# A change to a kernel

A Trainium2 kernel in raw Bass. Each change is traced through the code before it is run; then its result is given, and at the end why.

## The inputs

The reference program's inputs, by name, type and shape:

~~~text
x: float32 [32, 32, 128]
ctx_1024: float32 [32, 257, 128]
L0_xattn_wq: float32 [128, 128]
L0_xattn_bq: float32 [128]
L0_xattn_wk: float32 [128, 128]
L0_xattn_bk: float32 [128]
L0_xattn_wv: float32 [128, 128]
L0_xattn_bv: float32 [128]
L0_xattn_wo: float32 [128, 128]
L0_xattn_bo: float32 [128]
L0_attn_WA: float32 [128, 128]
L0_attn_WB: float32 [128, 128]
L0_attn_WAf: float32 [128, 128]
L0_attn_WBf: float32 [128, 128]
L0_attn_w1: float32 [1, 128]
L0_attn_w2: float32 [1, 128]
L0_attn_b: float32 [1]
L0_attn_Wc: float32 [1, 128]
L0_ffn_gate_kernel: float32 [128, 8]
L0_ffn_w0: float32 [8, 128, 512]
L0_ffn_w1: float32 [8, 128, 512]
L0_ffn_wo: float32 [8, 512, 128]
~~~

## The kernel

This version passes the check below. Parts that the changes do not touch are left out, as marked.

~~~python
from contextlib import ExitStack
import concourse.bass as bass
from concourse import mybir
F32 = mybir.dt.float32
F32R = mybir.dt.float32r
BF16 = mybir.dt.bfloat16
F16 = mybir.dt.float16
I32 = mybir.dt.int32
U32 = mybir.dt.uint32
ALU = mybir.AluOpType
ACT = mybir.ActivationFunctionType
AX = mybir.AxisListType
B, SQ, D = 32, 32, 128
SKV = 257
KEYS = 256
H, HD = 16, 8
G, J = 4, 4
TOK = B * SQ
NT = TOK // 128
BPT = 128 // SQ
E, F, FC = 8, 512, 4
HALF = TOK // 2
HT = NT // 2
TOPK = 2
SLOT_TILES = (TOPK * TOK + E * 127) // 128
SLOT_BUFS = 6
Y_BUFS = 4
LATE = 2
STORED = SLOT_TILES - LATE
TABLE_ROWS = TOPK * TOK
ROW = D + 2
EPS = 1e-5
Q_SCALE = float(HD) ** -0.5
# ... lines 34 to 40 stand in the diff
def build(nc, x, ctx_keys, ctx_last, weights, mix_back, vectors, rows, gate, w01, wo, out):
    with ExitStack() as stack:
        def sb(name, shape, dt=F32):
            return stack.enter_context(nc.sbuf_tensor(name, shape, dt))
        def sem(name):
            return stack.enter_context(nc.semaphore(name))
        x_tok = sb("x_tok", [128, NT, D])
        x1_tok = sb("x1_tok", [128, NT, D])
        x2_tok = sb("x2_tok", [128, NT, D])
# ... lines 50 to 52 left out
        gate_sb = sb("gate_sb", [128, E])
        last_sb = sb("last_sb", [128, B])
        ident = sb("ident", [128, 128])
# ... lines 56 to 98 left out
        top_at = sb("top_at", [128, NT, 8], U32)
        top_d = sb("top_d", [128, NT])
        pick = sb("pick", [128, TOPK, NT, E])
        chosen = sb("chosen", [128, NT, E], BF16)
        before = sb("before", [128, 128], BF16)
        ones = sb("ones", [128, 128], BF16)
        expert_before = sb("expert_before", [128, E, E])
        tile_starts = sb("tile_starts", [128, E])
        tile_no = sb("tile_no", [128, SLOT_TILES])
        square = sb("square", [128, E, E])
        n_tiles = sb("n_tiles", [128, E])
        first_tile = sb("first_tile", [128, E])
        end_tile = sb("end_tile", [128, E])
        pick_rank = sb("pick_rank", [128, TOPK, NT, E])
        rank_of = sb("rank_of", [128, TOPK, NT])
        rank_at = sb("rank_at", [128, TOPK, NT], U32)
        rank_tile = sb("rank_tile", [128, TOPK, NT], U32)
# ... lines 116 to 126 stand in the diff
        tile_expert_f = sb("tile_expert_f", [1, SLOT_TILES])
        tile_expert = sb("tile_expert", [1, SLOT_TILES], I32)
        rows_tok = sb("rows_tok", [128, NT, TOPK, ROW])
        empty_row = sb("empty_row", [128, ROW])
        w01_sb = sb("w01_sb", [128, E, 2, F])
        wo_sb = sb("wo_sb", [128, E, FC, D])
        table_loader = sb("table_loader", [128, 1])
        slot_sb = [sb(f"slot_sb{n}", [128, ROW]) for n in range(SLOT_BUFS)]
        slot_meta = sb("slot_meta", [128, SLOT_TILES, 2])
        slot_ft = [sb(f"slot_ft{n}", [128, 128]) for n in range(2)]
        silu_sb = [sb(f"silu_sb{n}", [128, F]) for n in range(2)]
        w01_now = [sb(f"w01_now{n}", [128, 2, F]) for n in range(2)]
        hid_ft = [sb(f"hid_ft{n}", [128, FC, 128]) for n in range(2)]
# ... lines 140 to 144 left out
        late_at = [z_ft[:, 0:TOK].rearrange("p (t r) -> p t r", r=128), sb("late_at1", [128, NT, 128])[:]]
# ... lines 146 to 149 left out
        bank = [stack.enter_context(nc.psum_tensor(f"bank{n}", [128, 512], F32)) for n in range(8)]
# ... lines 151 to 154 left out
        x_in = [sem(f"x_in{n}") for n in range(2)]
        w_in, vec_in, row_in, gate_in, last_in = (
            sem(n) for n in ("w_in", "vec_in", "row_in", "gate_in", "last_in"))
        ctx_in = [sem(f"ctx_in{n}") for n in range(CTX_BUFS)]
        expert_in, table_stored = sem("expert_in"), sem("table_stored")
        slot_in = [sem(f"slot_in{n}") for n in range(SLOT_BUFS)]
        y_stored = [sem(f"y_stored{n}") for n in range(Y_BUFS)]
        plane_in = [sem(f"plane_in{n}") for n in range(2 * TOPK)]
        planes_added, sum_ready, out_done = sem("planes_added"), sem("sum_ready"), sem("out_done")
        kv_done, kv_ready, kv_bias_ready, k_last_ready, qbd_ready = (
            sem(n) for n in ("kv_done", "kv_ready", "kv_bias_ready", "k_last_ready", "qbd_ready"))
        scores_done, max_ready, probs_ready, pt_done, pt0_ready, pt1_ready = (
            sem(n) for n in ("scores_done", "max_ready", "probs_ready", "pt_done", "pt0_ready", "pt1_ready"))
        last_kept, pv_done, o_masked_ready, o_half_ready, o_added = (
            sem(n) for n in ("last_kept", "pv_done", "o_masked_ready", "o_half_ready", "o_added"))
        masks_ready, scales_ready, scale_rows_ready, spread_done, spread_read, att_ready = (
            sem(n) for n in ("masks_ready", "scales_ready", "scale_rows_ready", "spread_done", "spread_read", "att_ready"))
        slot_turned, slot_ft_ready, gate_half_done, up_half_done, silu_ready, hid_ready = (
            sem(n) for n in ("slot_turned", "slot_ft_ready", "gate_half_done", "up_half_done",
                             "silu_ready", "hid_ready"))
        meta_kept = sem("meta_kept")
        token_no_ready, zero_ready, planes_cleared, late_at_ready, late_spread = (
            sem(n) for n in ("token_no_ready", "zero_ready", "planes_cleared", "late_at_ready", "late_spread"))
        gate_w_ready, up_w_ready, y_done, y_ready = (
            sem(n) for n in ("gate_w_ready", "up_w_ready", "y_done", "y_ready"))
        pool_step, dve_step = sem("pool_step"), sem("dve_step")
        consts_ready, xbo_ready, blocks_ready = (
            sem(n) for n in ("consts_ready", "xbo_ready", "blocks_ready"))
        ctx_first_in = sem("ctx_first_in")
        head_var, head_shift, late_normed, head_turned, head_ft_ready, head_q_done, head_q_ready = (
            sem(n) for n in ("head_var", "head_shift", "late_normed", "head_turned", "head_ft_ready", "head_q_done", "head_q_ready"))
        head_normed = [sem(f"head_normed{n}") for n in range(2)]
        late_ft_ready, late_q_ready, first_q_ready = sem("late_ft_ready"), sem("late_q_ready"), sem("first_q_ready")
        var_ready = sem("var_ready")
        shift_ready, rstd_ready = sem("shift_ready"), sem("rstd_ready")
        normed, norm_turned, norm_ft_ready, z_ready, edges_ready = (
            [sem(f"{name}{g}") for g in range(len(GROUPS))]
            for name in ("normed", "norm_turned", "norm_ft_ready", "z_ready", "edges_ready"))
        kl_done, kl_ready, wo_done = sem("kl_done"), sem("kl_ready"), sem("wo_done")
        mix_in, mix_ready, vectors_done, mixed_done, gamma_ready, u_x1_ready = (
            sem(n) for n in ("mix_in", "mix_ready", "vectors_done", "mixed_done", "gamma_ready", "u_x1_ready"))
        last_rows_ready = sem("last_rows_ready")
        logits_done, top_ready, top_w_ready, chosen_ready, ranks_done = (
# ... lines 198 to 207 stand in the diff
        def half(n):
            return slice(n * HALF, (n + 1) * HALF)
        def half_tiles(n):
            return slice(n * HT, (n + 1) * HT)
        def group(g):
            return range(*GROUPS[g])
        def group_tiles(g):
            return slice(*GROUPS[g])
        def group_tokens(g):
            return slice(128 * GROUPS[g][0], 128 * GROUPS[g][1])
        def group_batches(g):
            return slice(BPT * GROUPS[g][0], BPT * GROUPS[g][1])
        def group_columns(g):
# ... lines 221 to 227 stand in the diff
            return mixed_bank[g][:, (D + 1) * t:(D + 1) * (t + 1)]
        def y_stores(s):
            return 16 * (s // Y_BUFS + 1)
        def late_step(b):
            i = LATE_TILES[0] + (b - 1) // 2
            if b < 1 or i >= LATE_TILES[1]:
                return None, None
            return ("turn", "queries")[(b - 1) % 2], i
        def slot_loads(s):
            return 16 * (s // SLOT_BUFS + 1)
        @block.sync
        def _(sp):
            sp.dma_start(x_tok[:, 0, :], x[tile(0), :]).then_inc(x_in[0], 16)
            sp.dma_start(vec_sb[:], vectors).then_inc(vec_in, 16)
            sp.dma_start(x_tok[:, 1:NT, :], x[128:TOK, :].rearrange("(t p) d -> p t d", p=128)).then_inc(x_in[1], 16)
# ... lines 243 to 245 left out
            sp.dma_start(row_sb[:], rows.partition_broadcast(128)).then_inc(row_in, 16)
# ... lines 247 to 249 left out
            sp.dma_start(table[TABLE_ROWS:TABLE_ROWS + 1, :], empty_row[0:1, :]).then_inc(table_stored, 16)
            sp.wait_ge(zero_ready, 1)
            sp.dma_start(w01_sb[:, 0, :, :], w01[0]).then_inc(expert_in, 16)
            sp.dma_start(wo_sb[:, 0, :, :], wo[0]).then_inc(expert_in, 16)
            for i in range(1, B // BPT):
# ... lines 255 to 258 left out
                sp.dma_start(w01_sb[:, i, :, :], w01[i]).then_inc(expert_in, 16)
                sp.dma_start(wo_sb[:, i, :, :], wo[i]).then_inc(expert_in, 16)
            for c in range(TOPK):
                sp.dma_start(planes[TOK * c:TOK * (c + 1), :].rearrange("(p t) d -> p t d", t=NT),
                             zero_rows[:].unsqueeze(1).to_broadcast([128, NT, D])).then_inc(planes_cleared, 16)
            for g in range(len(GROUPS)):
                for c in range(TOPK):
# ... lines 266 to 269 left out
                    sp.dma_start(table[TOK * c + tokens.start:TOK * c + tokens.stop, :].rearrange("(t p) r -> p t r", p=128),
                                 rows_tok[:, group_tiles(g), c, :]).then_inc(table_stored, 16)
# ... lines 272 to 284 left out
        def _(pool):
            steps = [0]
            def own(ins):
                steps[0] += 1
                ins.then_inc(pool_step, 1)
                pool.wait_ge(pool_step, steps[0])
            def inverse_roots(nth):
                for g in range(len(GROUPS)):
                    t = group_tiles(g)
                    pool.wait_ge(var_ready, len(GROUPS) * (nth - 1) + g + 1)
                    if g < len(GROUPS) - 1:
                        own(pool.tensor_tensor(rstd[:, t], var_eps[:, t], minus_half[:, t], ALU.pow))
                        pool.tensor_tensor(shift[:, t], minus_mean[:, t], rstd[:, t], ALU.mult).then_inc(shift_ready, 1)
                    else:
                        pool.tensor_tensor(rstd[:, t], var_eps[:, t], minus_half[:, t], ALU.pow).then_inc(rstd_ready, 1)
            def head_inverse_roots(n):
# ... lines 301 to 304 left out
                else:
                    own(pool.tensor_tensor(rstd[:, t], var_eps[:, t], minus_half[:, t], ALU.pow))
                    pool.tensor_tensor(shift[:, t], minus_mean[:, t], rstd[:, t], ALU.mult).then_inc(head_shift, 1)
            def late_normalise(i):
                pool.tensor_scalar(norm_tok[:, i, :], x_tok[:, i, :], mean_var[:, i, 0:1], rstd[:, i:i + 1],
                                   ALU.subtract, ALU.mult).then_inc(late_normed, 1)
            own(pool.memset(minus_half[:], -0.5))
            own(pool.memset(ident[:], 0.0))
            pool.affine_select(out=ident[:], in_=ident[:], compare_op=ALU.not_equal, fill=1.0, base=0,
                               pattern=[[-1, 128]], channel_multiplier=1).then_inc(consts_ready, 1)
            own(pool.memset(head_block[:], 1.0))
            own(pool.affine_select(out=head_block[:], in_=head_block[:], compare_op=ALU.is_ge, fill=0.0,
                                   base=0, pattern=[[-HD, H]], channel_multiplier=1))
            pool.affine_select(out=head_block[:], in_=head_block[:], compare_op=ALU.is_ge, fill=0.0,
                               base=HD - 1, pattern=[[HD, H]], channel_multiplier=-1).then_inc(blocks_ready, 1)
            head_inverse_roots(0)
            head_inverse_roots(1)
            def expert_constants():
                own(pool.memset(head_rows[:], 1.0))
                own(pool.affine_select(out=head_rows[:], in_=head_rows[:], compare_op=ALU.is_ge, fill=0.0,
                                       base=0, pattern=[[-SQ, J], [0, HD]], channel_multiplier=1))
                pool.affine_select(out=head_rows[:], in_=head_rows[:], compare_op=ALU.is_ge, fill=0.0,
                                   base=SQ - 1, pattern=[[SQ, J], [0, HD]], channel_multiplier=-1).then_inc(blocks_ready, 1)
                pool.iota(expert_no[:], [[1, E]], base=0, channel_multiplier=0,
                          allow_small_or_imprecise_dtypes=True).then_inc(consts_ready, 1)
                pool.memset(zero_rows[:], 0.0).then_inc(zero_ready, 1)
                own(pool.memset(empty_row[:], 0.0))
                pool.memset(empty_row[:, D + 1:ROW], float(TOPK * TOK)).then_inc(empty_ready, 1)
                pool.iota(rows_tok[:, :, :, D + 1], [[1, NT], [TOK, TOPK]], base=0, channel_multiplier=NT,
                          allow_small_or_imprecise_dtypes=True).then_inc(consts_ready, 1)
                pool.iota(token_no[:], [[1, NT], [NT, 128]], base=0, channel_multiplier=0,
                          allow_small_or_imprecise_dtypes=True).then_inc(token_no_ready, 1)
                pool.iota(tile_starts[:], [[128, E]], base=0, channel_multiplier=0,
                          allow_small_or_imprecise_dtypes=True).then_inc(consts_ready, 1)
                pool.iota(tile_no[:], [[1, SLOT_TILES]], base=0, channel_multiplier=0,
# ... lines 340 to 347 stand in the diff
                own(pool.memset(before[:], 1.0))
                own(pool.memset(expert_before[:], 1.0))
                pool.affine_select(out=before[:], in_=before[:], compare_op=ALU.is_gt, fill=0.0, base=0,
                                   pattern=[[1, 128]], channel_multiplier=-1).then_inc(consts_ready, 1)
                pool.affine_select(out=expert_before[:], in_=expert_before[:], compare_op=ALU.is_gt, fill=0.0,
                                   base=0, pattern=[[1, E], [-1, E]], channel_multiplier=0).then_inc(consts_ready, 1)
            def mix_constants(m):
                if m == 0:
                    pool.memset(z_ft[:], 0.0).then_inc(mix_ready, 1)
                    pool.tensor_copy(end_sb[:, 0:D], ident[:])
                    pool.tensor_copy(end_sb[:, D:D + 1], vec_sb[:, V_W2]).then_inc(mix_ready, 1)
                elif m == 1:
                    pool.memset(first_ft[:], 0.0)
                    pool.tensor_tensor(mix_sb[:, 0, 0:D], w_sb[:, W_B], ident[:], ALU.subtract).then_inc(mix_ready, 1)
# ... lines 362 to 364 left out
            def residual(i):
                pool.wait_ge(row_in, 16)
                pool.wait_ge(x_in[min(i, 1)], 16)
                pool.tensor_tensor(x1_tok[:, i, :], x_tok[:, i, :], row_sb[:, 0, :], ALU.add).then_inc(xbo_ready, 1)
# ... lines 369 to 387 left out
            def add_heads(b):
                pool.wait_ge(o_masked_ready, b + 1)
                m, h = o_masked[b % 2], o_half[b % 2]
                pool.tensor_tensor(h[:], m[:, 0:2, :], m[:, 2:4, :], ALU.add).then_inc(o_half_ready, 1)
                pool.wait_ge(o_half_ready, b + 1)
                pool.tensor_tensor(o_ft[:, SQ * b:SQ * (b + 1)], h[:, 0, :], h[:, 1, :], ALU.add).then_inc(o_added, 1)
            def spread_scales(i):
# ... lines 395 to 399 left out
                pool.tensor_tensor(scale_rows[:, 0:parts, :, :, :].rearrange("p s k g q -> p (s k g) q"),
                                   scales[:, 0:parts, :].rearrange("p s n -> p (s n)").unsqueeze(2).to_broadcast(shape),
                                   query_ident[:].unsqueeze(1).to_broadcast(shape), ALU.mult).then_inc(scale_rows_ready, 1)
# ... lines 403 to 430 left out
            for g in range(len(GROUPS)):
                t = group_tiles(g)
                pool.wait_ge(normed[g], 1)
                pool.tensor_tensor(u_x1[:, t, :], norm_tok[:, t, :], x1_tok[:, t, :], ALU.add).then_inc(u_x1_ready, 1)
            inverse_roots(2)
            pool.wait_ge(normed[2], 2)
            for g in range(len(GROUPS)):
                t = group_tiles(g)
                pool.wait_ge(normed[g], 2)
                pool.tensor_copy(rows_tok[:, t, 1, 0:D], rows_tok[:, t, 0, 0:D]).then_inc(twin_ready, 1)
            def gather(s):
# ... lines 442 to 450 stand in the diff
            for s in range(STORED):
                pool.wait_ge(y_ready, s + 1)
                pool.indirect_dma_start(
                    planes, bass.IndirectOffsetOnAxis(y_row[s % Y_BUFS][:], 0), y_sb[s % Y_BUFS][:], None,
                    bounds_check=last_row, oob_is_err=False).then_inc(y_stored[s % Y_BUFS], 16)
                if s + SLOT_BUFS < SLOT_TILES:
                    pool.wait_ge(slot_turned, s + 1)
                    pool.wait_ge(meta_kept, s + 1)
                    gather(s + SLOT_BUFS)
            for n in range(2):
                t = half_tiles(n)
                for c in range(TOPK):
                    pool.wait_ge(plane_in[TOPK * n + c], 16)
                pool.tensor_tensor(planes_sb[1][:, t, :], planes_sb[0][:, t, :], planes_sb[1][:, t, :], ALU.add
                                   ).then_inc(planes_added, 1)
        @block.scalar
        def _(act):
            def normalise(nth, g, src, dst):
                act.wait_ge(shift_ready, 2 * (nth - 1) + g + 1)
                for t in group(g):
                    last = act.activation(dst[:, t, :], src[:, t, :], ACT.Identity, scale=rstd[:, t:t + 1],
                                          bias=shift[:, t:t + 1])
                last.then_inc(normed[g], 1)
            def shifted_features(g):
# ... lines 475 to 477 left out
                act.activation(z_batches(g)[:, :, 1:SQ], u[:, :, 1:SQ], ACT.Copy).then_inc(z_ready[g], 1)
                act.activation(end_ft[:, group_batches(g), SQ - 1:SQ], u[:, :, SQ - 1:SQ], ACT.Copy)
                act.activation(first_ft[:, group_batches(g), 0:1], u[:, :, 0:1], ACT.Copy).then_inc(edges_ready[g], 1)
            def gates(g):
                act.wait_ge(mixed_done, g + 1)
                columns = mixed_bank[g][:, 0:(D + 1) * len(group(g))].rearrange("p (t c) -> p t c", c=D + 1)[:, :, D]
                act.activation(gamma[:, group_tiles(g)], columns, ACT.Sigmoid, bias=vec_sb[:, V_B]).then_inc(gamma_ready, 1)
# ... lines 485 to 493 left out
            def head_normalise(n):
                act.wait_ge(head_shift, n + 1)
                for t in range(*HEAD_GROUPS[n]):
                    last = act.activation(norm_tok[:, t, :], x_tok[:, t, :], ACT.Identity, scale=rstd[:, t:t + 1],
                                          bias=shift[:, t:t + 1])
                last.then_inc(head_normed[n], 1)
            def head_features(n, src):
                act.wait_ge(head_turned, n + 1)
                t = slice(128 * HEAD_GROUPS[n][0], 128 * HEAD_GROUPS[n][1])
                act.activation(norm_ft[:, t], src, ACT.Copy).then_inc(head_ft_ready, 1)
# ... lines 504 to 508 left out
            act.activation(v_last[:], s_bank[0][:, B:2 * B], ACT.Copy).then_inc(kl_ready, 1)
# ... lines 510 to 517 left out
            def turned(b):
                for t in range(2):
# ... lines 520 to 522 left out
                    act.activation(pt_sb[b % 2][:, t, :], pt_bank[t][:], ACT.Copy).then_inc((pt0_ready, pt1_ready)[t], 1)
# ... lines 524 to 537 left out
            gates(1)
            normalise(2, 0, x2_tok, rows_tok[:, :, 0, 0:D])
            gates(2)
            features(0)
            normalise(2, 1, x2_tok, rows_tok[:, :, 0, 0:D])
            features(1)
            for g in range(len(GROUPS)):
                act.wait_ge(top_ready, g + 1)
                for c in range(TOPK):
# ... lines 547 to 579 stand in the diff
                act.wait_ge(gate_half_done, s + 1)
# ... lines 581 to 587 stand in the diff
            def keep_clock_up(products, free_bank):
                for _ in range(products):
                    pe.matmul(free_bank[:], ident[:], w_sb[:, 0:512], start=True, stop=True)
            def turn(nth, g, src, dst):
                pe.wait_ge(normed[g], nth)
                for n, t in enumerate(group(g)):
                    last = pe.transpose(dst[:, tile(n)], src[:, t, :], ident[:])
                last.then_inc(norm_turned[g], 1)
            def keep_warm(products):
                for _ in range(products):
                    pe.matmul(bank[3][:, 0:128], ident[:], ident[:], start=True, stop=True)
            def head_turn(n, dst):
                pe.wait_ge(head_normed[n], 1)
                first = HEAD_GROUPS[n][0]
                for t in range(*HEAD_GROUPS[n]):
                    last = pe.transpose(dst[:, tile(t - first)], norm_tok[:, t, :], ident[:])
                last.then_inc(head_turned, 1)
            def head_queries(n, dst):
                pe.wait_ge(head_ft_ready, n + 1)
                t = slice(128 * HEAD_GROUPS[n][0], 128 * HEAD_GROUPS[n][1])
# ... lines 608 to 622 left out
            def scores(b):
# ... lines 624 to 629 left out
                for g in range(G):
                    if b >= 1:
                        pe.wait_ge(probs_ready, G * (b - 1) + g + 1)
                    rows = slice(SQ * g, SQ * (g + 1))
                    pe.matmul(s_bank[g][:, 0:SKV], qbd_sb[b // BPT % 2][rows, b % BPT, :, :].rearrange("p j q -> p (j q)"),
                              kv_sb[b % KV_BUFS][rows, 0, :], start=True, stop=True).then_inc(scores_done, 1)
# ... lines 636 to 741 left out
            keep_clock_up(1, bank[5])
# ... lines 743 to 749 left out
            mix(2, range(2))
            pe.wait_ge(gate_in, 16)
            rows = rows_tok[:, :, 0, 0:D]
            turn(2, 0, rows, turn2_bank[0])
            keep_clock_up(1, bank[4])
            logits(0)
            keep_clock_up(1, bank[4])
            turn(2, 1, rows, turn2_bank[1])
# ... lines 758 to 788 stand in the diff
                    pe.wait_ge(slot_ft_ready, s)
                pe.transpose(bank[7][:, 0:128], slot_sb[s % SLOT_BUFS][:, 0:D], ident[:]).then_inc(slot_turned, 1)
# ... lines 791 to 801 stand in the diff
                pe.wait_ge(hid_ready, s + 1)
# ... lines 803 to 810 stand in the diff
                pe.wait_ge(late_at_ready, s - STORED + 1)
                pe.wait_ge(y_ready, s + 1)
                for n in range(2):
                    for t in range(HT):
# ... lines 815 to 836 stand in the diff
            spread_late(SLOT_TILES - 1)
        @block.vector
        def _(dve):
            steps = [0]
            def own(ins):
                steps[0] += 1
                ins.then_inc(dve_step, 1)
                dve.wait_ge(dve_step, steps[0])
            def row_sums(g, src):
# ... lines 846 to 848 left out
                last.then_inc(dve_step, 1)
            def variances(g):
                dve.wait_ge(dve_step, steps[0])
                for t in group(g):
                    last = dve.bn_aggr(mean_var[:, t, :], stats[:, t, :])
                own(last)
# ... lines 855 to 857 left out
                dve.tensor_scalar(var_eps[:, t], mean_var[:, t, 1], EPS, None, ALU.add).then_inc(var_ready, 1)
# ... lines 859 to 990 left out
            for b in range(B + 2):
# ... lines 992 to 1002 left out
                if b == B:
                    add_residual(0)
                    dve.wait_ge(vectors_done, 1)
                    dve.tensor_copy(mix_sb[:, :, D], bank[6][:, 384:386]).then_inc(mix_ready, 1)
# ... lines 1007 to 1028 left out
            def best(g):
# ... lines 1030 to 1032 left out
                own(last)
                dve.tensor_tensor(top_d[:, group_tiles(g)], top[:, group_tiles(g), 0], top[:, group_tiles(g), 1],
                                  ALU.subtract).then_inc(top_ready, 1)
            def best_at(g):
                for n, t in enumerate(group(g)):
                    last = dve.max_index(top_at[:, t, :], top[:, t, :], logits(g)[:, n, :])
                return last
            for g in range(len(GROUPS)):
                mixed_rows(g)
                row_sums(g, x2_tok)
                variances(g)
            best(0)
            normalise(2, x2_tok, rows_tok[:, :, 0, 0:D])
            best_at(0)
            features(2)
            best(1)
# ... lines 1049 to 1055 stand in the diff
                                         top_at[:, :, c:c + 1].to_broadcast(te), ALU.is_equal)
            own(last)
            dve.tensor_tensor(chosen[:], pick[:, 0, :, :], pick[:, 1, :, :], ALU.add).then_inc(chosen_ready, 1)
            ee = [128, E, E]
            cte = [128, TOPK, NT, E]
            def later(ins):
                steps[0] += 1
# ... lines 1063 to 1075 stand in the diff
            squared = later(dve.tensor_tensor(square[:], n_tiles[:].unsqueeze(1).to_broadcast(ee), expert_before[:], ALU.mult))
            dve.wait_ge(dve_step, ranked)
            ranked = later(dve.tensor_copy(rank_at[:], rank_of[:]))
            dve.wait_ge(dve_step, squared)
            placed = later(dve.tensor_reduce(first_tile[:], square[:], AX.X, ALU.add))
# ... lines 1081 to 1109 stand in the diff
            dve.tensor_scalar(tile_expert[:], tile_expert_f[:], float(E - 1), None, ALU.min
                              ).then_inc(tile_expert_ready, 1)
            def keep_meta(s):
                dve.wait_ge(slot_in[s % SLOT_BUFS], slot_loads(s))
# ... lines 1114 to 1121 stand in the diff
                n = s - STORED
                dve.wait_ge(meta_kept, s + 1)
# ... lines 1124 to 1129 stand in the diff
                dve.wait_ge(meta_kept, s + 1)
                if s >= Y_BUFS:
                    dve.wait_ge(y_stored[s % Y_BUFS], y_stores(s - Y_BUFS))
                if s < STORED:
                    dve.tensor_copy(y_row[s % Y_BUFS][:], slot_meta[:, s, 1:2])
                dve.tensor_scalar(y_sb[s % Y_BUFS][:], bank[5][:, 0:D], slot_meta[:, s, 0:1], None,
# ... lines 1136 to 1146 stand in the diff
                if s >= 2:
                    dve.wait_ge(y_done, s - 1)
                dve.tensor_tensor(hid_ft[s % 2][:].rearrange("p c r -> p (c r)"), silu_sb[s % 2][:], bank[2 + s % 2][:],
                                  ALU.mult).then_inc(hid_ready, 1)
                if s >= 1:
                    weigh_output(s - 1)
                if STORED <= s + 1 < SLOT_TILES:
                    place_late(s + 1)
            weigh_output(SLOT_TILES - 1)
            for n in range(2):
                dve.wait_ge(late_spread, 2 * (LATE - 1) + n + 1)
                dve.wait_ge(planes_added, n + 1)
                dve.tensor_tensor(out_sb[:, half_tiles(n), :].rearrange("p t d -> p (t d)"), bank[(4, 6)[n]][:],
                                  planes_sb[1][:, half_tiles(n), :].rearrange("p t d -> p (t d)"), ALU.add
                                  ).then_inc(sum_ready, 1)
def kernel(**inputs):
    import numpy as np
    import concourse.bacc as bacc
# ... lines 1165 to 1167 left out
    arrays = {
        "x": a["x"].reshape(TOK, D),
# ... lines 1170 to 1189 left out
~~~

## The check

Each version is built for the chip and then run in the instruction-level simulator with its race detector on. The run must end, and the outputs must be finite and agree with the reference within bounds. A version can fail by a data race, a semaphore race, a deadlock, NaN or inf, wrong values, a read of memory that it has not written, or a refusal by the build. The simulator fills memory that was never written with NaN and refuses most reads of bytes that still belong to an earlier tile.

## Change 1, to the kernel above

~~~diff
--- before.py
+++ after.py
@@ -34,7 +34,8 @@
 W_Q, W_K, W_V, W_O, W_B, W_BF = (slice(n * D, (n + 1) * D) for n in range(6))
 V_BQ, V_BK, V_BV, V_W1, V_W2, V_B = (slice(n, n + 1) for n in range(6))
 KV_BUFS, CTX_BUFS = 4, 3
-ACT_SETS = 4
+EARLY = 2
+FAR = 4096
 GROUPS = ((0, 3), (3, 6), (6, 8))
 HEAD_GROUPS = ((0, 1), (1, 4), (4, 6), (6, 8))
 LATE_TILES = (4, 8)
@@ -116,11 +117,15 @@
         first_of = sb("first_of", [128, TOPK, NT])
         slot_tile = sb("slot_tile", [128, TOPK, NT])
         slot_in_tile = sb("slot_in_tile", [128, TOPK, NT])
-        minus_row = sb("minus_row", [128, TOPK, NT])
-        slot_apart = sb("slot_apart", [128, ACT_SETS, 128], F16)
+        early_rank = sb("early_rank", [128, NT, EARLY])
+        far_slot_nos = sb("far_slot_nos", [128, 128])
+        one_col = sb("one_col", [128, 1])
+        seven_less = sb("seven_less", [128, E])
+        overflow = sb("overflow", [128, TOPK, NT])
         row_back = sb("row_back", [128, TOPK, NT])
         slot_nos = sb("slot_nos", [128, 128], F16)
         in_tile = sb("in_tile", [128, TOPK * NT, SLOT_TILES], F16)
+        row_in_tile = sb("row_in_tile", [128, TOPK * NT, SLOT_TILES], F16)
         at_slot = sb("at_slot", [128, TOPK * NT, 128], F16)
         slot_row = sb("slot_row", [128, SLOT_TILES], U32)
         tile_after = sb("tile_after", [1, SLOT_TILES, E])
@@ -198,10 +203,10 @@
             sem(n) for n in ("logits_done", "top_ready", "top_w_ready", "chosen_ready", "ranks_done"))
         empty_ready, twin_ready, tile_expert_ready, x2_ready = (
             sem(n) for n in ("empty_ready", "twin_ready", "tile_expert_ready", "x2_ready"))
-        in_tile_ready, at_slot_ready, slot_row_done, slot_row_ready = (
-            sem(n) for n in ("in_tile_ready", "at_slot_ready", "slot_row_done", "slot_row_ready"))
-        slot_in_tile_ready, slot_apart_ready, act_at_slot_ready = (
-            sem(n) for n in ("slot_in_tile_ready", "slot_apart_ready", "act_at_slot_ready"))
+        row_in_tile_ready, at_slot_ready, slot_row_done, slot_row_ready = (
+            sem(n) for n in ("row_in_tile_ready", "at_slot_ready", "slot_row_done", "slot_row_ready"))
+        early_rank_ready, apart_ready = (sem(n) for n in ("early_rank_ready", "apart_ready"))
+        early_at_ready = [sem(f"early_at_ready{n}") for n in range(EARLY)]
         block = stack.enter_context(nc.Block())
         def tile(t):
             return slice(t * 128, (t + 1) * 128)
@@ -221,7 +226,8 @@
             return slice(0, 128 * len(group(g)))
         wo_bank, mixed_bank = (bank[6], bank[3], bank[2]), (bank[5], bank[6], bank[7])
         turn1_bank, turn2_bank = (bank[0], bank[1], bank[4]), (bank[3], bank[0], bank[1])
-        logits_bank = (bank[2], bank[3], bank[4])
+        logits_bank = (bank[2], bank[3], bank[0])
+        ranks = bank[7][:, 192:192 + NT * E]
         def z_batches(g):
             return z_ft[:, group_tokens(g)].rearrange("p (b q) -> p b q", q=SQ)
         def mixed(g, t):
@@ -340,8 +346,11 @@
                           allow_small_or_imprecise_dtypes=True).then_inc(consts_ready, 1)
                 pool.iota(row_back[:], [[-TOK, TOPK], [-128, NT]], base=TABLE_ROWS, channel_multiplier=-1,
                           allow_small_or_imprecise_dtypes=True).then_inc(consts_ready, 1)
-                pool.iota(minus_row[:], [[TOK, TOPK], [128, NT]], base=-TABLE_ROWS, channel_multiplier=1,
+                pool.iota(far_slot_nos[:], [[1, 128]], base=-FAR, channel_multiplier=0,
                           allow_small_or_imprecise_dtypes=True).then_inc(consts_ready, 1)
+                pool.iota(seven_less[:], [[-1, E]], base=E - 1, channel_multiplier=0,
+                          allow_small_or_imprecise_dtypes=True).then_inc(consts_ready, 1)
+                pool.memset(one_col[:], 1.0).then_inc(consts_ready, 1)
                 pool.iota(slot_nos[:], [[1, 128]], base=0, channel_multiplier=0,
                           allow_small_or_imprecise_dtypes=True).then_inc(consts_ready, 1)
                 pool.memset(ones[:], 1.0).then_inc(consts_ready, 1)
@@ -442,9 +451,13 @@
                 pool.indirect_dma_start(slot_sb[s % SLOT_BUFS][:], None, table,
                                         bass.IndirectOffsetOnAxis(slot_row[:, s:s + 1], 0)
                                         ).then_inc(slot_in[s % SLOT_BUFS], 16)
+            pool.wait_ge(early_rank_ready, 1)
+            for t in range(NT):
+                pool.tensor_scalar(late_at[0][:, t, :], far_slot_nos[:], early_rank[:, t, 0:1], None, ALU.is_equal
+                                   ).then_inc(early_at_ready[0], 1)
             pool.wait_ge(table_stored, 16 * (TOPK * len(GROUPS) + 1))
             pool.wait_ge(slot_row_ready, 1)
-            for s in range(SLOT_BUFS):
+            for s in (0, 2, 1, 3, 4, 5):
                 gather(s)
             last_row = pool.to_reg(TOPK * TOK - 1)
             pool.wait_ge(planes_cleared, 16 * TOPK)
@@ -547,33 +560,35 @@
                     act.activation(rows_tok[:, group_tiles(g), c, D], top_d[:, group_tiles(g)], ACT.Sigmoid,
                                    scale=1.0 - 2.0 * c).then_inc(top_w_ready, 1)
             act.activation(table_loader[:], minus_half[:, 0:1], ACT.Silu)
-            act.wait_ge(consts_ready, 11)
-            act.wait_ge(slot_in_tile_ready, 1)
-            for n in range(ACT_SETS):
-                last = act.activation(slot_apart[:, n, :], slot_nos[:], ACT.Abs, scale=-1.0,
-                                      bias=slot_in_tile[:, TOPK - 1, NT - ACT_SETS + n:NT - ACT_SETS + n + 1])
-            last.then_inc(slot_apart_ready, 1)
-            act.wait_ge(slot_apart_ready, 1)
-            for n in range(ACT_SETS):
-                t = slice(NT - ACT_SETS + n, NT - ACT_SETS + n + 1)
-                last = act.activation(at_slot[:, TOPK * NT - ACT_SETS + n, :], slot_apart[:, n, :], ACT.Relu,
-                                      scale=minus_row[:, TOPK - 1, t], bias=row_back[:, TOPK - 1, t])
-            last.then_inc(act_at_slot_ready, 1)
+            def early_apart(t):
+                act.activation(late_at[1][:, t, :], far_slot_nos[:], ACT.Abs, scale=-1.0,
+                               bias=early_rank[:, t, 1:2]).then_inc(apart_ready, 1)
+            def early_at(t):
+                act.wait_ge(apart_ready, t + 1)
+                act.activation(late_at[1][:, t, :], late_at[1][:, t, :], ACT.Relu, scale=-1.0,
+                               bias=one_col[:]).then_inc(early_at_ready[1], 1)
             def slot_features(s):
                 act.wait_ge(slot_turned, s + 1)
                 if s >= 2:
                     act.wait_ge(up_half_done, s - 1)
-                act.activation(slot_ft[s % 2][:], bank[7][:, 0:128], ACT.Copy).then_inc(slot_ft_ready, 1)
+                source = bank[1] if s == 1 else bank[7]
+                act.activation(slot_ft[s % 2][:], source[:, 0:128], ACT.Copy).then_inc(slot_ft_ready, 1)
             def gate_weights(s):
                 expert = act.value_load(tile_expert[0:1, s:s + 1], min_val=0, max_val=E - 1)
-                if s >= 2:
-                    act.wait_ge(gate_half_done, s - 1)
+                act.wait_ge(gate_half_done, s - 1)
                 act.activation(w01_now[s % 2][:, 0, :], w01_sb[:, bass.ds(expert, 1), 0, :].rearrange("p e f -> p (e f)"),
                                ACT.Copy).then_inc(gate_w_ready, 1)
+            act.wait_ge(consts_ready, 13)
+            act.wait_ge(early_rank_ready, 1)
+            early_apart(0)
+            for t in range(NT):
+                if t + 1 < NT:
+                    early_apart(t + 1)
+                early_at(t)
+                if t == 4:
+                    slot_features(0)
             act.wait_ge(expert_in, 32 * E)
             act.wait_ge(tile_expert_ready, 1)
-            gate_weights(0)
-            slot_features(0)
             for s in range(SLOT_TILES):
                 if s + 1 < SLOT_TILES:
                     slot_features(s + 1)
@@ -581,7 +596,7 @@
                 if s >= 2:
                     act.wait_ge(hid_ready, s - 1)
                 act.activation(silu_sb[s % 2][:], bank[s % 2][:], ACT.Silu).then_inc(silu_ready, 1)
-                if s + 1 < SLOT_TILES:
+                if E <= s + 1 < SLOT_TILES:
                     gate_weights(s + 1)
         @block.tensor
         def _(pe):
@@ -758,31 +773,38 @@
             turn(2, 2, rows, turn2_bank[2])
             logits(1)
             logits(2)
+            def keep_sum(n):
+                pe.matmul(bank[(4, 6)[n]][:], ident[:], x2_tok[:, half_tiles(n), :].rearrange("p t d -> p (t d)"),
+                          start=True, stop=False, skip_group_check=True)
+            keep_sum(0)
             pe.wait_ge(chosen_ready, 1)
-            pe.wait_ge(consts_ready, 11)
+            pe.wait_ge(consts_ready, 13)
             for t in range(NT):
                 last = pe.matmul(bank[7][:, 128:128 + E], ones[:], chosen[:, t, :], start=(t == 0),
                                  stop=(t == NT - 1))
             last.then_inc(ranks_done, 1)
-            pe.matmul(bank[6][:, 0:NT * E], before[:], chosen[:].rearrange("p t e -> p (t e)"),
+            pe.matmul(ranks, before[:], chosen[:].rearrange("p t e -> p (t e)"),
                       start=True, stop=False, skip_group_check=True)
             for t in range(1, NT):
-                last = pe.matmul(bank[6][:, t * E:NT * E], ones[:],
+                last = pe.matmul(ranks[:, t * E:NT * E], ones[:],
                                  chosen[:, 0:NT - t, :].rearrange("p t e -> p (t e)"),
                                  start=False, stop=(t == NT - 1), skip_group_check=True)
             last.then_inc(ranks_done, 1)
-            pe.wait_ge(in_tile_ready, 1)
-            for n in range(TOPK * NT):
-                if n % NT == 0:
-                    pe.wait_ge(at_slot_ready, n // NT + 1)
-                elif n == TOPK * NT - ACT_SETS:
-                    pe.wait_ge(act_at_slot_ready, 1)
-                last = pe.matmul(bank[5][:, 0:SLOT_TILES], at_slot[:, n, :], in_tile[:, n, :],
-                                 start=(n == 0), stop=(n == TOPK * NT - 1))
-            last.then_inc(slot_row_done, 1)
-            for n in range(2):
-                pe.matmul(bank[(4, 6)[n]][:], ident[:], x2_tok[:, half_tiles(n), :].rearrange("p t d -> p (t d)"),
-                          start=True, stop=False, skip_group_check=True)
+            keep_sum(1)
+            def early_features(s):
+                for t in range(NT):
+                    pe.wait_ge(early_at_ready[s], t + 1)
+                    last = pe.matmul((bank[7], bank[1])[s][:, 0:128], rows_tok[:, t, 0, 0:D], late_at[s][:, t, :],
+                                     start=(t == 0), stop=(t == NT - 1))
+                last.then_inc(slot_turned, 1)
+            def name_slots():
+                pe.wait_ge(row_in_tile_ready, 1)
+                for n in range(TOPK * NT):
+                    if n % NT == 0:
+                        pe.wait_ge(at_slot_ready, n // NT + 1)
+                    last = pe.matmul(bank[5][:, 0:SLOT_TILES], at_slot[:, n, :], row_in_tile[:, n, :],
+                                     start=(n == 0), stop=(n == TOPK * NT - 1))
+                last.then_inc(slot_row_done, 1)
             def turn_slots(s):
                 pe.wait_ge(slot_in[s % SLOT_BUFS], slot_loads(s))
                 if s >= 1:
@@ -791,11 +813,13 @@
             def half_hidden(s, m):
                 if m == 0:
                     pe.wait_ge(slot_ft_ready, s + 1)
-                pe.wait_ge((gate_w_ready, up_w_ready)[m], s + 1)
+                if s >= E:
+                    pe.wait_ge((gate_w_ready, up_w_ready)[m], s - E + 1)
                 if s >= 2:
                     pe.wait_ge((silu_ready, hid_ready)[m], s - 1)
+                weights_now = w01_sb[:, s, m, :] if s < E else w01_now[s % 2][:, m, :]
                 for c in range(FC):
-                    last = pe.matmul(bank[2 * m + s % 2][:, tile(c)], w01_now[s % 2][:, m, tile(c)], slot_ft[s % 2][:],
+                    last = pe.matmul(bank[2 * m + s % 2][:, tile(c)], weights_now[:, tile(c)], slot_ft[s % 2][:],
                                      start=True, stop=True)
                 last.then_inc((gate_half_done, up_half_done)[m], 1)
             def project(s):
@@ -803,8 +827,8 @@
                 if s >= 1:
                     pe.wait_ge(y_ready, s)
                 for c in range(FC):
-                    last = pe.matmul(bank[5][:, 0:D], hid_ft[s % 2][:, c, :],
-                                     wo_sb[:, bass.ds(expert[s], 1), c, :].rearrange("p e d -> p (e d)"),
+                    rows = wo_sb[:, s, c, :] if s < E else wo_sb[:, bass.ds(expert[s], 1), c, :].rearrange("p e d -> p (e d)")
+                    last = pe.matmul(bank[5][:, 0:D], hid_ft[s % 2][:, c, :], rows,
                                      start=(c == 0), stop=(c == FC - 1))
                 last.then_inc(y_done, 1)
             def spread_late(s):
@@ -815,22 +839,26 @@
                         last = pe.matmul(bank[(4, 6)[n]][:, tile(t)], late_at[s - STORED][:, HT * n + t, :],
                                          y_sb[s % Y_BUFS][:], start=False, stop=(s == SLOT_TILES - 1), skip_group_check=True)
                     last.then_inc(late_spread, 1)
-            pe.wait_ge(tile_expert_ready, 1)
             pe.wait_ge(expert_in, 32 * E)
             expert = {}
             def load_expert(s):
                 expert[s] = pe.value_load(tile_expert[0:1, s:s + 1], min_val=0, max_val=E - 1)
-            load_expert(0)
-            turn_slots(0)
-            for s in range(SLOT_TILES):
+            early_features(0)
+            half_hidden(0, 0)
+            name_slots()
+            half_hidden(0, 1)
+            early_features(1)
+            pe.wait_ge(slot_row_ready, 1)
+            for s in range(1, SLOT_TILES):
                 half_hidden(s, 0)
-                if s + 1 < SLOT_TILES:
+                if s + 1 == E:
+                    pe.wait_ge(tile_expert_ready, 1)
+                if E <= s + 1 < SLOT_TILES:
                     load_expert(s + 1)
                 if s + 1 < SLOT_TILES:
                     turn_slots(s + 1)
                 half_hidden(s, 1)
-                if s >= 1:
-                    project(s - 1)
+                project(s - 1)
                 if s > STORED:
                     spread_late(s - 1)
             project(SLOT_TILES - 1)
@@ -1049,7 +1077,7 @@
             best(2)
             best_at(1)
             own(best_at(2))
-            dve.wait_ge(consts_ready, 11)
+            dve.wait_ge(consts_ready, 13)
             te = [128, NT, E]
             for c in range(TOPK):
                 last = dve.tensor_tensor(pick[:, c, :, :], expert_no[:].unsqueeze(1).to_broadcast(te),
@@ -1063,13 +1091,14 @@
                 ins.then_inc(dve_step, 1)
                 return steps[0]
             dve.wait_ge(ranks_done, 2)
-            squared = later(dve.tensor_tensor(square[:], bank[7][:, 128:128 + E].unsqueeze(2).to_broadcast(ee),
-                                              tile_starts[:].unsqueeze(1).to_broadcast(ee), ALU.is_gt))
-            picked = later(dve.tensor_tensor(
-                pick_rank[:], pick[:],
-                bank[6][:, 0:NT * E].rearrange("p (t e) -> p t e", e=E).unsqueeze(1).to_broadcast(cte), ALU.mult))
+            rank = ranks.rearrange("p (t e) -> p t e", e=E)
+            squared = later(dve.tensor_tensor(square[:, :, 1:E], bank[7][:, 128:128 + E].unsqueeze(2).to_broadcast([128, E, E - 1]),
+                                              tile_starts[:, 1:E].unsqueeze(1).to_broadcast([128, E, E - 1]), ALU.is_gt))
+            picked = later(dve.tensor_tensor(pick_rank[:], pick[:], rank.unsqueeze(1).to_broadcast(cte), ALU.mult))
+            dve.scalar_tensor_tensor(out=early_rank[:], in0=chosen[:, :, 0:EARLY], scalar=-float(FAR), in1=rank[:, :, 0:EARLY],
+                                     op0=ALU.mult, op1=ALU.add).then_inc(early_rank_ready, 1)
             dve.wait_ge(dve_step, squared)
-            counted = later(dve.tensor_reduce(n_tiles[:], square[:], AX.X, ALU.add))
+            counted = later(dve.tensor_reduce(n_tiles[:], square[:, :, 1:E], AX.X, ALU.add))
             dve.wait_ge(dve_step, picked)
             ranked = later(dve.tensor_reduce(rank_of[:], pick_rank[:], AX.X, ALU.add))
             dve.wait_ge(dve_step, counted)
@@ -1081,29 +1110,38 @@
             dve.wait_ge(dve_step, ranked)
             ranked = later(dve.tensor_scalar(rank_tile[:], rank_at[:], 7, None, ALU.logical_shift_right))
             dve.wait_ge(dve_step, placed)
+            placed = later(dve.tensor_tensor(end_tile[:], first_tile[:], seven_less[:], ALU.add))
+            dve.wait_ge(dve_step, ranked)
+            slotted = later(dve.scalar_tensor_tensor(out=slot_in_tile[:], in0=rank_tile[:], scalar=-128.0, in1=rank_of[:],
+                                                     op0=ALU.mult, op1=ALU.add))
+            dve.wait_ge(dve_step, placed)
             picked = later(dve.tensor_tensor(pick_rank[:], pick[:],
-                                             first_tile[:].unsqueeze(1).unsqueeze(1).to_broadcast(cte), ALU.mult))
-            dve.wait_ge(dve_step, ranked)
-            dve.scalar_tensor_tensor(out=slot_in_tile[:], in0=rank_tile[:], scalar=-128.0, in1=rank_of[:],
-                                     op0=ALU.mult, op1=ALU.add).then_inc(slot_in_tile_ready, 1)
+                                             end_tile[:].unsqueeze(1).unsqueeze(1).to_broadcast(cte), ALU.mult))
+            ranked = later(dve.tensor_scalar(overflow[:], rank_tile[:], 0, None, ALU.is_gt))
             dve.wait_ge(dve_step, picked)
             own(dve.tensor_reduce(first_of[:], pick_rank[:], AX.X, ALU.add))
-            own(dve.tensor_tensor(slot_tile[:], first_of[:], rank_tile[:], ALU.add))
+            own(dve.tensor_tensor(first_of[:], first_of[:], rank_tile[:], ALU.add))
+            own(dve.tensor_tensor(first_of[:], first_of[:], overflow[:], ALU.mult))
+            own(dve.tensor_tensor(slot_tile[:], first_of[:], top_at[:, :, 0:TOPK].rearrange("p t c -> p c t"), ALU.add))
             ne = [128, TOPK, NT, SLOT_TILES]
-            dve.tensor_tensor(in_tile[:].rearrange("p (c t) s -> p c t s", c=TOPK),
-                              slot_tile[:].unsqueeze(3).to_broadcast(ne),
-                              tile_no[:].unsqueeze(1).unsqueeze(1).to_broadcast(ne), ALU.is_equal).then_inc(in_tile_ready, 1)
-            dve.wait_ge(slot_in_tile_ready, 1)
+            own(dve.tensor_tensor(in_tile[:].rearrange("p (c t) s -> p c t s", c=TOPK),
+                                  slot_tile[:].unsqueeze(3).to_broadcast(ne),
+                                  tile_no[:].unsqueeze(1).unsqueeze(1).to_broadcast(ne), ALU.is_equal))
+            dve.tensor_tensor(row_in_tile[:].rearrange("p (c t) s -> p c t s", c=TOPK),
+                              in_tile[:].rearrange("p (c t) s -> p c t s", c=TOPK),
+                              row_back[:].unsqueeze(3).to_broadcast(ne), ALU.mult).then_inc(row_in_tile_ready, 1)
+            dve.wait_ge(dve_step, slotted)
             for c in range(TOPK):
-                for t in range(NT - ACT_SETS * c):
-                    last = dve.tensor_scalar(at_slot[:, NT * c + t, :], slot_nos[:], slot_in_tile[:, c, t:t + 1],
-                                             row_back[:, c, t:t + 1], ALU.is_equal, ALU.mult)
+                for t in range(NT):
+                    last = dve.tensor_scalar(at_slot[:, NT * c + t, :], slot_nos[:], slot_in_tile[:, c, t:t + 1], None,
+                                             ALU.is_equal)
                 last.then_inc(at_slot_ready, 1)
             dve.wait_ge(slot_row_done, 1)
             dve.tensor_scalar(slot_row[:], bank[5][:, 0:SLOT_TILES], -1.0, float(TABLE_ROWS), ALU.mult, ALU.add
                               ).then_inc(slot_row_ready, 1)
             se = [1, SLOT_TILES, E]
-            own(dve.tensor_tensor(end_tile[:], first_tile[:], n_tiles[:], ALU.add))
+            own(dve.scalar_tensor_tensor(out=end_tile[:], in0=first_tile[:], scalar=float(E), in1=n_tiles[:],
+                                         op0=ALU.add, op1=ALU.add))
             own(dve.tensor_tensor(tile_after[:], tile_no[0:1, 0:SLOT_TILES].unsqueeze(2).to_broadcast(se),
                                   end_tile[0:1, :].unsqueeze(1).to_broadcast(se), ALU.is_ge))
             own(dve.tensor_reduce(tile_expert_f[:], tile_after[:], AX.X, ALU.add))
@@ -1114,8 +1152,7 @@
                 dve.tensor_copy(slot_meta[:, s, :], slot_sb[s % SLOT_BUFS][:, D:ROW]).then_inc(meta_kept, 1)
             def up_weights(s):
                 expert = dve.value_load(tile_expert[0:1, s:s + 1], min_val=0, max_val=E - 1)
-                if s >= 2:
-                    dve.wait_ge(up_half_done, s - 1)
+                dve.wait_ge(up_half_done, s - 1)
                 dve.tensor_copy(w01_now[s % 2][:, 1, :], w01_sb[:, bass.ds(expert, 1), 1, :].rearrange("p e f -> p (e f)")
                                 ).then_inc(up_w_ready, 1)
             def place_late(s):
@@ -1124,6 +1161,7 @@
                 own(dve.tensor_scalar(late_token[n][:], slot_meta[:, s, 1:2], float(TOK), -float(TOK), ALU.is_ge, ALU.mult))
                 own(dve.tensor_tensor(late_token[n][:], late_token[n][:], slot_meta[:, s, 1:2], ALU.add))
                 dve.wait_ge(token_no_ready, 1)
+                dve.wait_ge(slot_ft_ready, EARLY)
                 dve.tensor_scalar(late_at[n], token_no[:], late_token[n][:], None, ALU.is_equal).then_inc(late_at_ready, 1)
             def weigh_output(s):
                 dve.wait_ge(y_done, s + 1)
@@ -1136,11 +1174,11 @@
                                   ALU.mult).then_inc(y_ready, 1)
             dve.wait_ge(expert_in, 32 * E)
             dve.wait_ge(tile_expert_ready, 1)
-            up_weights(0)
             keep_meta(0)
             for s in range(SLOT_TILES):
-                if s + 1 < SLOT_TILES:
+                if s + 1 < SLOT_TILES and s >= 1:
                     keep_meta(s + 1)
+                if E <= s + 1 < SLOT_TILES:
                     up_weights(s + 1)
                 dve.wait_ge(silu_ready, s + 1)
                 dve.wait_ge(up_half_done, s + 1)
~~~

### Trace

1. Hunks in order.
- Names: `ACT_SETS` goes; `EARLY = 2` and `FAR = 4096` come.
- Buffers: `minus_row` and `slot_apart` go; `early_rank`, `far_slot_nos`, `one_col`, `seven_less`, `overflow`, `row_in_tile` come.
- Semaphores: `row_in_tile_ready`, `early_rank_ready`, `apart_ready`, `early_at_ready[2]` replace four others.
- Banks: `logits_bank[2]` moves from bank 4 to bank 0; `ranks` moves from bank 6 to bank 7 columns 192:256.
- Pool constants: one iota replaced, two constants added. Pool also fills `late_at[0]` and gathers in the order 0,2,1,3,4,5.
- ACT: fills `late_at[1]`; `slot_features(1)` reads bank 1; gate weights are copied only for s >= 8.
- PE: `keep_sum`, `early_features`, `name_slots`; the slot loop starts at 1.
- DVE: new tile numbering, `early_rank`, `place_late` waits on `slot_ft_ready`, and `keep_meta`/`up_weights` get new conditions.

2. Constants. Old `consts_ready` total was 11. Losing `minus_row` and gaining `far_slot_nos`, `seven_less`, `one_col` gives 13, which all three waits use. Pool reads `far_slot_nos` after `early_rank_ready`, which DVE raises only after `consts_ready` 13, so that read is ordered. Growth in SBUF is 736 bytes for `row_in_tile` and about 700 more, against 1,088 removed; small.

3. Tile numbering. `SLOT_TILES = (2048 + 1016) // 128 = 23`. `n_tiles` counts thresholds 128..896 exceeded, so it holds overflow tiles. For an overflow row, `slot_tile` = first_tile + 7 - e + rank_tile + e, which is 8 + first_tile + (rank_tile - 1). For rank_tile 0, `overflow` zeroes the term and `top_at` gives e. `end_tile` = first_tile + 8 + n_tiles, so the expert named for s >= 8 is right. The need is the sum of max(1, ceil(c/128)) and stays at most 23. Numbering holds.

4. Early one-hots. A chosen token has `early_rank` = rank - 4096, equal to `far_slot_nos` at column rank. An unchosen one stays at rank >= 0 and never matches. On ACT, |rank - j| then Relu(1 - .) gives the same one-hot, with `apart_ready` t + 1 between the two. `rows_tok[:, t, 0, 0:D]` as stationary and `late_at` as moving give features by slot, the shape `slot_ft` wants.

5. Does `early_features(0)` overwrite bank 7 while DVE reads `ranks`? The `early_rank` instruction is DVE's last reader of bank 7, and Pool's one-hots wait for its `early_rank_ready`; PE waits for them through `early_at_ready[0]`. The Trainium skill's PSUM page says DVE's queue is strict FIFO, and the earlier two readers precede it there. Its `start=True` clears bits, not data. This closes.

6. Banks 0, 1 and 4. `logits(2)` writes bank 0, which held `turn2_bank[1]`; `logits(1)` runs before it and uses the features copied out of that bank (its wait is left out). `half_hidden(1, 0)` overwrites bank 1 only after `slot_ft_ready` 2, raised by ACT's read of it. `keep_sum(0)` in bank 4 follows every printed `keep_clock_up` there.

7. Start of the loops. PE: `early_features(0)` raises `slot_turned` to 1; ACT, after `early_at(4)`, runs `slot_features(0)`; `half_hidden(0, 0)` proceeds; `name_slots` takes DVE's masks; `early_features(1)` raises `slot_turned` to 2. DVE raises `slot_row_ready` and `tile_expert_ready`. No cycle appears. At s = 1, `turn_slots(2)` makes it 3. Counts agree. `gate_w_ready` at s = 8 needs 1, supplied by `gate_weights(8)`; `up_w_ready` likewise.

8. Does every slot's metadata get copied? The only writer of `slot_meta` is `dve.tensor_copy(slot_meta[:, s, :], slot_sb[...][:, D:ROW]).then_inc(meta_kept, 1)` in `keep_meta`. Calls: `keep_meta(0)` before the loop, then `if s + 1 < SLOT_TILES and s >= 1: keep_meta(s + 1)`.
- s = 0: no call.
- s = 1: `keep_meta(2)`, `meta_kept` becomes 2.
- s = 2: `keep_meta(3)`, `meta_kept` becomes 3.
- s = 21: `keep_meta(22)`, `meta_kept` becomes 22.
`keep_meta(1)` is never issued. The loop body's remaining lines, `weigh_output`, `place_late` and `up_weights` are all printed and none calls it.

9. Who reads row 1? At s = 1 DVE runs `weigh_output(0)`, whose wait for `meta_kept` 1 is honest. At s = 2 it runs `weigh_output(1)`: `dve.wait_ge(meta_kept, s + 1)` needs 2 and finds 3, so it passes on the strength of slots 0 and 2. Then `dve.tensor_copy(y_row[1][:], slot_meta[:, 1, 1:2])` and the `tensor_scalar` with `slot_meta[:, 1, 0:1]` read bytes that no instruction has written. Those bytes are the simulator's NaN fill.

10. Can the run reach that point? It needs `y_done` 2 from `project(1)`, at PE's s = 2, which needs `hid_ready` 2 from DVE's s = 1. `half_hidden(2, .)` needs `slot_ft_ready` 3 from slot 2's gather, already issued. Nothing blocks it.

11. Later consequences. Pool's `gather(7)` refills `slot_sb[1]` after `meta_kept` 2 with no one having waited for gather 1's `slot_in[1]`. At the end `place_late(22)` waits for `meta_kept` 23 while only 22 increments exist, so the run would also hang. Both lie after step 9: `gather(7)` needs `y_ready` 2, which `weigh_output(1)` raises.

12. Weighing. The numbering, one-hots and bank moves hold. The missing `keep_meta(1)` is certain on every schedule. Its first effect is the read of unwritten `slot_meta[:, 1, :]`, ahead of the certain final hang. The forecast is a failure by a read of memory never written; a NaN report or the hang are the alternative ways it could surface.

Verdict before the run: it reads memory that it has not written, or goes out of bounds (chance of passing: 3 in 100).

### Result

The version read memory that it had not written, or went out of bounds.

~~~text
RuntimeError: Attempt to read data for sbuf tensor slot_meta (id: 114) accessed memory that's uninitialized
~~~

## Trying a fix

Steps 8 and 9 found this: the uninitialized read of `slot_meta` is row 1, in `weigh_output(1)`, because the guard `s >= 1` drops `keep_meta(1)`. A repair can issue that call between `keep_meta(0)` and `keep_meta(2)`; after the first `hid_ready` keeps the changed guard.

~~~diff
--- before.py
+++ after.py
@@ -1189,4 +1189,6 @@
                 if s >= 1:
                     weigh_output(s - 1)
+                else:
+                    keep_meta(1)
                 if STORED <= s + 1 < SLOT_TILES:
                     place_late(s + 1)
~~~

`meta_kept` now counts slots 0 to 22 in order and reaches 23, so `weigh_output(1)` reads written bytes and `place_late(22)` can pass. `gather(7)` follows a real wait on `slot_in[1]`. The new wait needs only gather 1, which Pool issues without waiting for a weighed output, so no cycle arises. No SBUF is added. What remains is a race or wrong value in the later slots, which the first run never reached. Chance of passing: 87 in 100.

The patched version passed the check.

The pass confirms that slot 1's copy was the missing piece and that its place in the first trip causes no deadlock or race in the simulator; the patched version was not run on a chip. That the failing read was of row 1 is deduced from the code. The patch cures the fault and takes back no line of the change. Dropping `and s >= 1` from the guard would also issue the call, but ahead of the first `hid_ready`.

## Why change 1 failed

The rule is the check's own: a version can fail by a read of memory that it has not written. A semaphore counts copies and does not name slots, so a wait can pass for a row that was skipped. Before the change the guard was only `if s + 1 < SLOT_TILES`, so the trip at s = 0 filled row 1.

A chip would be harmed, by the code: slot 1's weights and row indices would be stale bytes, and `meta_kept` would later fall short (not run).

The trace in hindsight. Step 8 decided it by listing the calls; step 9 followed the miscounted semaphore to the read. Step 11 is false on where the hang would come: "At the end `place_late(22)` waits for `meta_kept` 23". That call is not reached. `place_late(21)` at s = 20 needs 22 while slots 0 and 2 to 21 give 21 increments, and the next copy stands behind it on DVE, so the hang would come there (not run).

Step 11's missing wait, `gather(7)` refilling `slot_sb[1]` with no wait on `slot_in[1]`, and the hang are both absent from the patched version: `keep_meta(1)` waits on that load, and 22 copies precede `place_late(21)`.

Step 6 rested partly on a left-out wait. The pass supports the numbering, one-hots and bank moves of steps 3 to 7 in the simulator.

To carry over. When a change peels early trips off a loop with a shifted index such as `s + 1`, list every index that each per-slot call still receives, and check, wherever a wait relies on it, that a counting semaphore's value n still means that slots 0 to n - 1 are done.
